# A change to a kernel

A Trainium2 kernel in raw Bass. Each change is traced through the code before it is run; then its result is given, and at the end why.

## The inputs

From the reference program:

~~~python
kernel_name = 'mk_lm_tower_d1_tok_ids768_r4_7f8bb7'
~~~

The reference program's inputs, by name, type and shape:

~~~text
x: int32 [4, 1024]
L0_tok_W: float32 [8000, 192]
L0_attn_ln_w: float32 [192]
L0_attn_ln_b: float32 [192]
L0_attn_in_proj_w: float32 [768, 192]
L0_attn_conv_w: float32 [384, 1, 4]
L0_attn_conv_b: float32 [384]
L0_attn_x_proj_w: float32 [80, 384]
L0_attn_dt_proj_w: float32 [384, 48]
L0_attn_dt_proj_b: float32 [384]
L0_attn_A_log: float32 [384, 16]
L0_attn_D_param: float32 [384]
L0_attn_out_proj_w: float32 [192, 384]
L0_ffn_ln_gamma: float32 [192]
L0_ffn_ln_beta: float32 [192]
L0_ffn_router_w: float32 [192, 8]
L0_ffn_w1: float32 [8, 192, 768]
L0_ffn_w2: float32 [8, 768, 192]
~~~

## The kernel

This version passes the check below. Parts that the changes do not touch are left out, as marked.

~~~python
from contextlib import ExitStack
import numpy as np
import concourse.bass as bass
from concourse import mybir
F32 = mybir.dt.float32
BF16 = mybir.dt.bfloat16
U32 = mybir.dt.uint32
I32 = mybir.dt.int32
ALU = mybir.AluOpType
ACT = mybir.ActivationFunctionType
AX_X = mybir.AxisListType.X
P = 128
VOCAB = 8000
D = 192
DH = D - P
DI = 384
MT = DI // P
N = 16
TAPS = 4
R = 48
BATCH, SEQ = 4, 1024
TOK = BATCH * SEQ
CH = 512
TPC = CH // P
HALVES = SEQ // CH
NCH = TOK // CH
GT = TOK // P
DFF, E = 768, 8
FT = DFF // P
EPS = 1e-5
DT0, B0, C0, XR = 0, 64, 96, 112
CG = 2
ROW_ID, ROW_W, ROW_E, ROW = D, D + 1, D + 3, D + 5
TS = 256
TT = TS // P
LIST = TOK + TS
PAD_ROW = E * LIST
NT = 40
assert (2 * TOK + E * (TS - 1)) // TS < NT and NT % 4 == 0
HALO = TAPS - 1
HS = 4
AHEAD = 3
PAST = 0x7FFFFFFF
EXP_LN = "natural_log_exp_and_others"
ORDER = ["pre CONV2", "post OUT0", "post OUT1", "pre RES0", "pre XP", "pre RES1", "pre DT0", "pre DT1",
         "post TA", "post TB", "pre DT2", "pre RES2", "post LOGITS", "early TA", "early TB", "early IN0",
         "early IN1", "early IN2", "post RANKS", "early CONV0", "early CONV1"]
USES = len(ORDER)
EARLY = [x[6:] for x in ORDER if x.startswith("early ")]
PRE = [x[4:] for x in ORDER if x.startswith("pre ")]
POST = [x[5:] for x in ORDER if x.startswith("post ")]
assert len(ORDER) == len(EARLY) + len(PRE) + len(POST)
EMPTY = ("RANKS",)
FIRST_USE = len(POST) - len(EMPTY)
FIRST_SCAN = 2 * len(EARLY) + len(PRE)
def bank_of(b, i):
    return i % 2, b * USES + i // 2
# ... lines 58 to 71 left out
def post_use(b, r, what):
    if isinstance(b, int) and 2 * b + r >= NCH - 2:
        return bank_of(0, FIRST_SCAN + (NCH - 1) * USES + (2 * b + r - NCH + 2) * len(POST) + POST.index(what))
    return bank_of(b, FIRST_SCAN + (r + 1) * USES + ORDER.index("post " + what))
def settle(eng, passed):
    eng.sem_inc(passed, 1)
def mamba_moe(nc, ids, emb, c128, ident_d, sel_d, before_d, w_in, w_x, w_dt, w_out, router_w, w1, w2,
              out, c_scratch, lists):
    with ExitStack() as ctx:
        def sb(name, shape, dt=F32, stack=ctx):
            return stack.enter_context(nc.sbuf_tensor(name, shape, dt))
        def ps(name, shape, stack=ctx):
            return stack.enter_context(nc.psum_tensor(name, shape, F32))
        def sem(name):
            return ctx.enter_context(nc.semaphore(name))
# ... lines 87 to 91 left out
            def __init__(self, name):
                self.stats = sb(f"{name}_stats", [P, TPC, 6])
                self.mv = sb(f"{name}_mv", [P, TPC, 2])
                self.var_eps = sb(f"{name}_var_eps", [P, TPC])
                self.rstd = sb(f"{name}_rstd", [P, TPC])
                self.stats_done = sem(f"{name}_stats_done")
                self.aggr_done = sem(f"{name}_aggr_done")
                self.var_ready = sem(f"{name}_var_ready")
                self.rstd_done = sem(f"{name}_rstd_done")
                self.norm_done = sem(f"{name}_norm_done")
# ... lines 102 to 114 left out
        passed = sem("passed")
# ... lines 116 to 123 left out
        def cols(width):
            nonlocal at
            v = vec[:, at:at + MT * width].rearrange("p (m k) -> p m k", m=MT)
            at += MT * width
            return v
        conv_w, conv_b, dt_b, d_par, a_log = cols(TAPS), cols(1), cols(1), cols(1), cols(N)
        def layer_norm_stats(dve, w, src, k):
            for i in range(TPC):
                last = nc.vector.bn_stats(w.stats[:, i, :], src[i])
            last.then_inc(w.stats_done, 1)
            dve.wait_ge(w.stats_done, k + 1)
            settle(dve, passed)
            for i in range(TPC):
                last = nc.vector.bn_aggr(w.mv[:, i, :], w.stats[:, i, :])
            last.then_inc(w.aggr_done, 1)
            dve.wait_ge(w.aggr_done, k + 1)
            nc.vector.tensor_scalar(w.var_eps[:, :], w.mv[:, :, 1], EPS, None, ALU.add).then_inc(w.var_ready, 1)
        def layer_norm_power(pool, w, k):
            pool.wait_ge(w.var_ready, k + 1)
            nc.gpsimd.tensor_tensor(w.rstd[:, :], w.var_eps[:, :], minus_half[:, :], ALU.pow)\
                .then_inc(w.rstd_done, 1)
        def layer_norm_apply(dve, w, src, dst, k):
            dve.wait_ge(w.rstd_done, k + 1)
            for i in range(TPC):
                last = nc.vector.tensor_scalar(dst[i], src[i], w.mv[:, i, 0:1], w.rstd[:, i:i + 1],
                                               ALU.subtract, ALU.mult)
            last.then_inc(w.norm_done, 1)
            dve.wait_ge(w.norm_done, k + 1)
        with ExitStack() as mctx:
# ... lines 153 to 181 left out
            before = sb("before", [P, P], F32, mctx)
# ... lines 183 to 257 left out
            def no(b, r):
                return b * 2 + r
            @block.sync
            def _(sp):
                sp.dma_start(ids_sb[:, :], ids).then_inc(ids_in, 16)
                for dst, src in ((vec[:, :], c128), (ident[:, :], ident_d), (sel[:, :, :], sel_d),
                                 (w_in_a[:, :], w_in[0:P, :]), (w_in_b[:, :], w_in[P:D, :]),
                                 (w_x_sb[:, :, :], w_x.rearrange("(m p) r -> p m r", p=P)),
                                 (w_dt_sb[:, :], w_dt), (before[:, :], before_d),
                                 (router_a[:, :], router_w[0:P, :]), (router_b[:, :], router_w[P:D, :]),
                                 (w_out_sb[:, :, :], w_out.rearrange("(m p) r -> p m r", p=P))):
                    sp.dma_start(dst, src).then_inc(weights_in, 16)
                def spread_c(b, r, first=False):
                    c, s = no(b, r), r % 2
                    sp.wait_ge(rows_ready, 2 * c + 2)
                    sp.dma_start(c_scratch[s], c_rows[:, :]).then_inc(c_stored, 16)
                    sp.wait_ge(c_stored, 16 * c + 16)
                    settle(sp, passed)
                    for g in range(N // CG):
                        if not (first and g < 2):
                            sp.wait_ge(hc_ready, c * N + (g - 1) * CG + 2)
                            settle(sp, passed)
                        src = c_scratch[s:s + 1, g * CG:(g + 1) * CG, :].broadcast_to([P, CG, CH])
                        sp.dma_start(c_bc[:, g % 2, :, :], src).then_inc(c_loaded[g % 2], 16)
                def store_residual(b, r):
                    c = no(b, r)
                    sp.wait_ge(residual_added, c + 1)
                    settle(sp, passed)
                    src = h_all[:, bass.ds(c * TPC, TPC), :]
                    sp.dma_start(out[bass.ds(c * CH, CH), :].rearrange("(g p) d -> p g d", p=P), src)\
                        .then_inc(stored, 16)
                spread_c(0, 0, first=True)
                with sp.Fori(0, BATCH - 1) as b:
                    spread_c(b, 1)
                    store_residual(b, 0)
                    spread_c(b, 2)
                    store_residual(b, 1)
                spread_c(BATCH - 1, 1)
                store_residual(BATCH - 1, 0)
                store_residual(BATCH - 1, 1)
                sp.wait_ge(stored, 16 * NCH)
                sp.wait_ge(pad_ready, 1)
                sp.dma_start(lists[PAD_ROW:PAD_ROW + TS, :].rearrange("(i p) d -> p i d", p=P), pad[:, :, :])\
                    .then_inc(padded, 16)
                sp.wait_ge(table_ready, 1)
                for e in range(E):
                    end = sp.value_load(count_i[0:1, e:e + 1], min_val=e * LIST, max_val=e * LIST + TOK)
                    sp.dma_start(lists[bass.ds(end, TS), :].rearrange("(i p) d -> p i d", p=P), pad[:, :, :])\
                        .then_inc(padded, 16)
                sp.wait_ge(padded, 16 * (E + 1))
            @block.gpsimd
            def _(pool):
# ... lines 310 to 322 left out
                for g in range(GT):
                    if g in (0, TPC):
                        pool.wait_ge(h_zero, 1 if g == 0 else 2)
                    if g == 2 * TPC:
                        pool.wait_ge(half_ready, 1)
                    if g >= 2 * TPC and g % 2 == 0 and (g - 2 * TPC) // 2 < 4:
                        layer_norm_power(pool, pre_norm, (g - 2 * TPC) // 2)
                    nc.gpsimd.indirect_dma_start(
                        h_all[:, g, :], None, emb, bass.IndirectOffsetOnAxis(ids_sb[:, g:g + 1].bitcast(U32), 0),
                        bounds_check=VOCAB - 1, oob_is_err=False).then_inc(gathered[min(g // TPC, 2)], 16)
                def scatter(b, r, k):
                    s, choice, i = r % 2, k // TPC, k % TPC
                    nc.gpsimd.indirect_dma_start(
                        lists, bass.IndirectOffsetOnAxis(slot[:, s, choice, i:i + 1], 0), row[:, s, i, :], None,
                        bounds_check=E * LIST - 1, oob_is_err=False).then_inc(scattered[s], 16)
                def scan_chunk(b, r, first=False, last=False):
                    c, s = no(b, r), r % 2
                    for n in range(N):
# ... lines 341 to 378 left out
            def _(act):
# ... lines 380 to 385 left out
                def evacuate(b, r, u, dst, r0=0, r1=P, **kw):
                    k, uses = pre_use(b, r, u)
                    act.wait_ge(filled[k], uses + 1)
                    func = ACT.Identity if kw else ACT.Copy
                    nc.scalar.activation(dst, work[k][r0:r1, :], func, **kw).then_inc(freed[k], 1)
                def post_norm_out(b, r):
                    for what, dst, r1, part in (("TA", xm_a, P, 0), ("TB", xm_b, DH, 1)):
                        k, uses = post_use(b, r, what)
                        act.wait_ge(filled[k], uses + 1)
                        nc.scalar.activation(dst[:, :], work[k][0:r1, :], ACT.Identity,
                                             scale=gamma[part], bias=beta[part]).then_inc(freed[k], 1)
                def router_exp(b, r):
                    act.wait_ge(soft_step, 2 * no(b, r) + 2)
                    nc.scalar.activation(prob[:, 1, :, :], prob[:, 0, :, :], ACT.Exp).then_inc(prob_exp, 1)
                def norm_out(b, r, part):
                    dst, rows = ((xn_a, P), (xn_b, DH))[part]
                    evacuate(b, r, ("TA", "TB")[part], dst[:, :], 0, rows, scale=ln_w[part], bias=ln_b[part])
                def xin_out(b, r, m):
                    if m == 0:
                        act.wait_ge(halo_ready, no(b, r) + 1)
                    evacuate(b, r, f"IN{m}", xin[:, m, HALO:HALO + CH])
                def gres_out(b, r, m):
                    evacuate(b, r, f"RES{m}", gres[:, r % 2, m, :])
                def conv_out(b, r, m):
                    evacuate(b, r, f"CONV{m}", u_sb[:, r % 2, m, :], bias=conv_b[:, m, :])
                def silus(b, r, gate_chunk):
                    k, uses = pre_use(b, r, "CONV2")
                    act.wait_ge(freed[k], uses + 2)
                    nc.scalar.activation(u_sb[:, r % 2, :, :], u_sb[:, r % 2, :, :], ACT.Silu).then_inc(silu_done, 1)
                    if gate_chunk:
                        nc.scalar.activation(gres[:, 1 - r % 2, :, :], gres[:, 1 - r % 2, :, :], ACT.Silu)\
                            .then_inc(silu_done, 1)
                    nc.scalar.preload_act_table_set(EXP_LN)
                def rows_out(b, r):
                    c = no(b, r)
                    k, uses = pre_use(b, r, "XP")
                    act.wait_ge(filled[k], uses + 1)
                    nc.scalar.activation(b_rows[:, :], work[k][B0:B0 + N, :], ACT.Copy).then_inc(rows_ready, 1)
                    if not (isinstance(c, int) and c == 0):
                        act.wait_ge(c_stored, 16 * c)
                    nc.scalar.activation(c_rows[:, :], work[k][C0:C0 + N, :], ACT.Copy).then_inc(rows_ready, 1)
                    evacuate(b, r, "XP", dt_sb[:, :], DT0, DT0 + R)
                def dt_out(b, r, m):
                    evacuate(b, r, f"DT{m}", delta[:, r % 2, m, :], bias=dt_b[:, m, :])
                def softplus_abs(b, r):
                    c, s = no(b, r), r % 2
                    for m in range(MT):
                        k, uses = pre_use(b, r, f"DT{m}")
                        act.wait_ge(freed[k], uses + 2)
                    nc.scalar.activation(du[:, s, :, :], delta[:, s, :, :], ACT.Abs).then_inc(abs_done, 1)
                def softplus_exp(b, r):
                    c, s = no(b, r), r % 2
                    act.wait_ge(abs_done, c + 1)
                    nc.scalar.activation(du[:, s, :, :], du[:, s, :, :], ACT.Exp, scale=-1.0).then_inc(exp_done, 1)
                    act.wait_ge(exp_done, c + 1)
                    nc.scalar.activation(sp_one[:, :, :], du[:, s, :, :], ACT.Copy, bias=1.0).then_inc(one_done, 1)
                def softplus_ln(b, r):
                    act.wait_ge(sp_step, 2 * no(b, r) + 1)
                    nc.scalar.activation(sp_one[:, :, :], sp_one[:, :, :], ACT.Ln).then_inc(ln_done, 1)
                def scan_chunk(b, r, first=False, last=False):
                    c, s = no(b, r), r % 2
                    act.wait_ge(delta_ready, c + 1)
# ... lines 448 to 521 left out
            def _(pe):
                pe.wait_ge(weights_in, 16 * 11)
                pe.wait_ge(diag_ready, 1)
                def claim(use):
                    k, uses = use
                    pe.wait_ge(freed[k], uses + 1)
                    return k
                def moved(b, r, u):
                    k, uses = pre_use(b, r, u)
                    pe.wait_ge(freed[k], uses + 2)
                def turn(b, r, part):
                    pe.wait_ge(pre_norm.norm_done, 2 * no(b, r) + 2)
                    u, c0, rows = (("TA", 0, P), ("TB", P, DH))[part]
                    k = claim(pre_use(b, r, u))
                    settle(pe, passed)
                    for i in range(TPC):
                        mm = nc.tensor.transpose(work[k][0:rows, i * P:(i + 1) * P],
                                                 x1[:, i, c0:c0 + rows], ident[:, :])
                    mm.then_inc(filled[k], 1)
                def project_in(b, r, u, m):
                    if u == "IN0":
                        moved(b, r, "TA")
                        moved(b, r, "TB")
                    k = claim(pre_use(b, r, u))
                    nc.tensor.matmul(work[k][:, :], w_in_a[:, m * P:(m + 1) * P], xn_a[:, :], start=True, stop=False)
                    nc.tensor.matmul(work[k][:, :], w_in_b[:, m * P:(m + 1) * P], xn_b[:, :], start=False, stop=True)\
                        .then_inc(filled[k], 1)
                def convolve(b, r, m):
                    moved(b, r, f"IN{m}")
                    k = claim(pre_use(b, r, f"CONV{m}"))
                    for tap in range(TAPS):
                        mm = nc.tensor.matmul(work[k][:, :], conv_diag[:, m, tap, :], xin[:, m, tap:tap + CH],
                                              start=(tap == 0), stop=(tap == TAPS - 1))
                    mm.then_inc(filled[k], 1)
                def project_x(b, r):
                    c = no(b, r)
                    pe.wait_ge(silu_done, 2 * c + 1)
                    k = claim(pre_use(b, r, "XP"))
                    for m in range(MT):
                        mm = nc.tensor.matmul(work[k][0:XR, :], w_x_sb[:, m, :], u_sb[:, r % 2, m, :],
                                              start=(m == 0), stop=(m == MT - 1))
                    mm.then_inc(filled[k], 1)
                def project_dt(b, r, m):
                    moved(b, r, "XP")
                    k = claim(pre_use(b, r, f"DT{m}"))
                    nc.tensor.matmul(work[k][:, :], w_dt_sb[:, m * P:(m + 1) * P], dt_sb[:, :],
                                     start=True, stop=True).then_inc(filled[k], 1)
                def post_turn(b, r):
                    pe.wait_ge(post_norm.norm_done, 2 * no(b, r) + 2)
                    for what, c0, rows in (("TA", 0, P), ("TB", P, DH)):
                        k = claim(post_use(b, r, what))
                        settle(pe, passed)
                        for i in range(TPC):
                            mm = nc.tensor.transpose(work[k][0:rows, i * P:(i + 1) * P],
                                                     row[:, r % 2, i, c0:c0 + rows], ident[:, :])
                        mm.then_inc(filled[k], 1)
                def route(b, r):
                    for what in ("TA", "TB"):
                        k, uses = post_use(b, r, what)
                        pe.wait_ge(freed[k], uses + 2)
                    k = claim(post_use(b, r, "LOGITS"))
                    for i in range(TPC):
                        for part, (xm, rt) in enumerate(((xm_a, router_a), (xm_b, router_b))):
                            mm = nc.tensor.matmul(work[k][:, i * E:(i + 1) * E], xm[:, i * P:(i + 1) * P], rt[:, :],
                                                  start=(part == 0), stop=(part == 1))
                    mm.then_inc(filled[k], 1)
                def rank(b, r):
                    pe.wait_ge(picked, no(b, r) + 1)
                    k = claim(post_use(b, r, "RANKS"))
                    both = pick[:, 2, :, :].rearrange("p i e -> p (i e)")
                    nc.tensor.matmul(work[k][:, 0:TPC * E], before[:, :], both, start=True, stop=True)
                    nc.tensor.matmul(work[k][:, TPC * E:2 * TPC * E], ones[:, :], both, start=True, stop=True)\
                        .then_inc(filled[k], 1)
                def project_out(b, r, pair):
                    pe.wait_ge(gated, no(b, r) + 1)
                    k = claim(post_use(b, r, f"OUT{pair}"))
                    for i in range(2):
                        t = (2 * pair + i) * P
                        for m in range(MT):
                            mm = nc.tensor.matmul(work[k][:, i * D:(i + 1) * D], yg[:, m, t:t + P],
                                                  w_out_sb[:, m, :], start=(m == 0), stop=(m == MT - 1))
                    mm.then_inc(filled[k], 1)
                def broadcast_b(b, r, n):
                    if n >= N:
                        r, n = r + 1, n - N
                    c = no(b, r)
                    if n == 0:
                        pe.wait_ge(parts_ready, c + 1)
                    pe.wait_ge(dbu_ready, c * N + n + 1)
                    nc.tensor.matmul(b_bc[:, :], sel[:, n, :], b_parts[:, r % 2, :], start=True, stop=True)\
                        .then_inc(b_bc_ready, 1)
                def skip(b, r):
                    c = no(b, r)
                    if not (isinstance(c, int) and c == 0):
                        pe.wait_ge(gated, c)
                    for m in range(MT):
                        nc.tensor.matmul(y_ps[:, m, :], d_diag[:, m, :], u_sb[:, r % 2, m, :], start=True, stop=False)
                def scan_chunk(b, r, first=False, last=False):
                    c = no(b, r)
                    if first:
                        for n in range(AHEAD):
                            broadcast_b(b, r, n)
                    for n in range(N):
# ... lines 625 to 628 left out
                        for m in range(MT):
                            mm = nc.tensor.matmul(y_ps[:, m, :], ident[:, :], hc[:, n % HS, m, :],
                                                  start=False, stop=(n == N - 1))
                        mm.then_inc(hc_added, 1)
                        if n > 0 and not (last and n + AHEAD >= N):
                            broadcast_b(b, r, n + AHEAD)
# ... lines 635 to 703 left out
            def _(dve):
# ... lines 705 to 731 left out
                def norm_source(b, r):
                    return [h_all[:, bass.ds((no(b, r)) * TPC + i, 1), :].rearrange("p a d -> p (a d)")
                            if not isinstance(b, int) else h_all[:, no(b, r) * TPC + i, :] for i in range(TPC)]
                def norm_stats(b, r, step):
                    layer_norm_stats(dve, pre_norm, norm_source(b, r) if step == 0 else x1_tiles, 2 * no(b, r) + step)
                def norm_apply(b, r, step):
                    if step == 0 and not (isinstance(b, int) and no(b, r) == 0):
                        pb, pr = (b, r - 1)
                        k, uses = pre_use(pb, pr, "TB")
                        dve.wait_ge(filled[k], uses + 1)
                    layer_norm_apply(dve, pre_norm, norm_source(b, r) if step == 0 else x1_tiles, x1_tiles,
                                     2 * no(b, r) + step)
                def next_halo(b, r):
                    k, uses = pre_use(b, r - 1, "CONV2")
                    dve.wait_ge(filled[k], uses + 1)
                    settle(dve, passed)
                    if r % 2:
                        nc.vector.tensor_copy(xin[:, :, 0:HALO], xin[:, :, CH:CH + HALO]).then_inc(halo_ready, 1)
                    else:
                        nc.vector.memset(xin[:, :, 0:HALO], 0.0).then_inc(halo_ready, 1)
# ... lines 752 to 767 left out
                def softplus_mid(b, r):
                    c, s = no(b, r), r % 2
                    dve.wait_ge(one_done, c + 1)
                    nc.vector.scalar_tensor_tensor(du[:, s, :, :], sp_one[:, :, :], 1.0, du[:, s, :, :],
                                                   ALU.subtract, ALU.subtract).then_inc(sp_step, 1)
                    dve.wait_ge(sp_step, 2 * c + 1)
                    nc.vector.scalar_tensor_tensor(delta[:, s, :, :], delta[:, s, :, :], 0.0, du[:, s, :, :],
                                                   ALU.max, ALU.subtract).then_inc(sp_step, 1)
                def softplus_end(b, r):
                    c, s = no(b, r), r % 2
                    dve.wait_ge(ln_done, c + 1)
                    dve.wait_ge(sp_step, 2 * c + 2)
                    nc.vector.tensor_tensor(delta[:, s, :, :], delta[:, s, :, :], sp_one[:, :, :], ALU.add)\
                        .then_inc(delta_ready, 1)
                    dve.wait_ge(delta_ready, c + 1)
                    dve.wait_ge(silu_done, 2 * c + 1)
                    nc.vector.tensor_tensor(du[:, s, :, :], delta[:, s, :, :], u_sb[:, s, :, :], ALU.mult)\
                        .then_inc(du_ready, 1)
                def post_norm_source(b, r):
                    if isinstance(b, int):
                        return [h_all[:, no(b, r) * TPC + i, :] for i in range(TPC)]
                    return [h_all[:, bass.ds(no(b, r) * TPC + i, 1), :].rearrange("p a d -> p (a d)")
                            for i in range(TPC)]
                def post_norm_first(b, r):
                    for pair in range(TPC // 2):
                        k, uses = post_use(b, r, f"OUT{pair}")
                        dve.wait_ge(freed[k], uses + 2)
                    settle(dve, passed)
                    layer_norm_stats(dve, post_norm, post_norm_source(b, r), 2 * no(b, r))
                def post_norm_mid(b, r):
                    c = no(b, r)
                    x3_tiles = [x3[:, i, :] for i in range(TPC)]
                    layer_norm_apply(dve, post_norm, post_norm_source(b, r), x3_tiles, 2 * c)
                    h = h_all[:, bass.ds(c * TPC, TPC), :]
                    nc.vector.tensor_tensor(h, h, x3[:, :, :], ALU.add).then_inc(residual_added, 1)
                    layer_norm_stats(dve, post_norm, x3_tiles, 2 * c + 1)
                def post_norm_last(b, r):
                    c, s = no(b, r), r % 2
                    if not (isinstance(c, int) and c == 0):
                        dve.wait_ge(scattered[s], 16 * 2 * TPC * (b + (r + 1) // 2))
                    layer_norm_apply(dve, post_norm, [x3[:, i, :] for i in range(TPC)],
                                     [row[:, s, i, 0:D] for i in range(TPC)], 2 * c + 1)
                def router_max(b, r):
                    c = no(b, r)
                    k, uses = post_use(b, r, "LOGITS")
                    dve.wait_ge(filled[k], uses + 1)
                    logits = work[k][:, 0:TPC * E].rearrange("p (i e) -> p i e", e=E)
                    nc.vector.tensor_reduce(col[:, 0, :], logits, AX_X, ALU.max).then_inc(soft_step, 1)
                    dve.wait_ge(soft_step, 2 * c + 1)
                    nc.vector.tensor_tensor(prob[:, 0, :, :], logits,
                                            col[:, 0, :].unsqueeze(2).broadcast_to([P, TPC, E]),
                                            ALU.subtract).then_inc(soft_step, 1)
                    dve.wait_ge(soft_step, 2 * c + 2)
                    settle(dve, freed[k])
                def choose(b, r):
                    c, s = no(b, r), r % 2
# ... lines 824 to 832 left out
                    dve.wait_ge(t, 8 * c + 3)
                    settle(dve, passed)
                    for i in range(TPC):
                        last = nc.vector.max(top[:, i, :], prob[:, 2, i, :])
                    last.then_inc(t, 1)
                    dve.wait_ge(t, 8 * c + 4)
                    settle(dve, passed)
                    for i in range(TPC):
                        last = nc.vector.max_index(top_i[:, i, :], top[:, i, :], prob[:, 2, i, :])
# ... lines 842 to 860 left out
                def find_slots(b, r):
# ... lines 862 to 874 left out
                    dve.wait_ge(rank_step, 6 * c + 5)
                    settle(dve, freed[k])
                    nc.vector.tensor_tensor(placed[:, :, :, :], pick[:, 0:2, :, :],
                                            place[:, :, :].unsqueeze(1).broadcast_to([P, 2, TPC, E]), ALU.mult)\
# ... lines 879 to 883 left out
                def gate(b, r):
                    c = no(b, r)
                    dve.wait_ge(hc_added, (c + 1) * N + HS)
                    dve.wait_ge(silu_done, 2 * c + (2 if isinstance(c, int) and c == NCH - 1 else 3))
                    nc.vector.tensor_tensor(yg[:, :, :], y_ps[:, :, :], gres[:, r % 2, :, :], ALU.mult)\
                        .then_inc(gated, 1)
                def add_out(b, r, pair):
                    k, uses = post_use(b, r, f"OUT{pair}")
                    dve.wait_ge(filled[k], uses + 1)
                    h = h_all[:, bass.ds(no(b, r) * TPC + 2 * pair, 2), :]
                    nc.vector.tensor_tensor(h, h, work[k][:, 0:2 * D].rearrange("p (a d) -> p a d", a=2),
                                            ALU.add).then_inc(freed[k], 1)
                def scan_chunk(b, r, first=False, last=False):
                    c, s = no(b, r), r % 2
                    dve.wait_ge(du_ready, c + 1)
                    if s == 1:
                        dve.wait_ge(last_saved, (b + 1) * N + 2)
                    for n in range(N):
                        q = c * N + n
                        dve.wait_ge(b_bc_ready, q + 1)
                        if not (first and n == 0):
                            dve.wait_ge(scanned, q * MT)
                        nc.vector.tensor_tensor(
# ... lines 907 to 913 left out
                        for m in range(MT):
                            dve.wait_ge(decay_ready, q * MT + m + 1)
                            init = 0.0 if s == 0 else h_last[:, m, n:n + 1]
                            nc.vector.tensor_tensor_scan(hst[:, n % 2, m, :], decay[m],
                                                         dbu[:, n % 2, m, :], init, ALU.mult, ALU.add)\
                                .then_inc(scanned, 1)
                        if not first and n == 1:
                            gate(b, r - 1)
                        if not first:
                            if n in (4, 5):
                                add_out(b, r - 1, n - 4)
# ... lines 925 to 932 left out
                            if n == 13:
                                choose(b, r - 1)
                        if not last:
                            if n == 3:
                                norm_stats(b, r + 2, 0)
# ... lines 938 to 945 left out
                            if n == 13:
                                softplus_mid(b, r + 1)
                    if not last:
                        softplus_end(b, r + 1)
                    if not first:
                        find_slots(b, r - 1)
                for k in range(2):
# ... lines 953 to 962 left out
                dve.wait_ge(gathered[2], 16 * (GT - 2 * TPC))
                scan_chunk(0, 0, first=True)
                with dve.Fori(0, BATCH - 1) as b:
                    scan_chunk(b, 1)
                    scan_chunk(b, 2)
                scan_chunk(BATCH - 1, 1, last=True)
                gate(BATCH - 1, 1)
                for pair in range(TPC // 2):
# ... lines 971 to 978 left out
                def step(instruction):
                    steps[0] += 1
                    instruction.then_inc(table_step, 1)
                    dve.wait_ge(table_step, steps[0])
# ... lines 983 to 992 left out
                step(nc.vector.scalar_tensor_tensor(
                    fit[:, :, :], tile_no[:, :].unsqueeze(2).broadcast_to([P, NT, E]), 1.0 / TS,
                    tile_end[:, :].unsqueeze(1).broadcast_to([P, NT, E]), ALU.mult, ALU.is_ge))
                step(nc.vector.tensor_reduce(te_f[:, :], fit[:, :, :], AX_X, ALU.add))
                step(nc.vector.tensor_scalar(te_i[:, :], te_f[:, :], float(E - 1), None, ALU.min))
                step(nc.vector.tensor_tensor(fit[:, :, :], te_f[:, :].unsqueeze(2).broadcast_to([P, NT, E]),
                                             expert_no[:, :].unsqueeze(1).broadcast_to([P, NT, E]), ALU.is_equal))
                step(nc.vector.tensor_tensor(fit[:, :, :], fit[:, :, :],
                                             tiles_of[:, :].unsqueeze(1).broadcast_to([P, NT, E]), ALU.mult))
                step(nc.vector.tensor_reduce(row_f[:, :], fit[:, :, :], AX_X, ALU.add))
                step(nc.vector.tensor_scalar(idle[:, :], te_f[:, :], float(E), None, ALU.is_lt))
                step(nc.vector.tensor_tensor(idle[:, :], idle[:, :], tile_no[:, :], ALU.mult))
                step(nc.vector.tensor_tensor(row_f[:, :], row_f[:, :], idle[:, :], ALU.add))
                step(nc.vector.tensor_scalar(idle[:, :], te_f[:, :], float(E), float(PAD_ROW), ALU.is_ge, ALU.mult))
                step(nc.vector.tensor_tensor(row_i[:, :], row_f[:, :], idle[:, :], ALU.add))
                nc.vector.tensor_copy(count_i[:, :], end).then_inc(table_ready, 1)
        with ExitStack() as fctx:
            xt = sb("xt", [P, 4, TT, ROW], F32, fctx)
            xt_a = sb("xt_a", [P, 2, TS], F32, fctx)
            xt_b = sb("xt_b", [DH, 2, TS], F32, fctx)
            w1_a = sb("w1_a", [P, 2, DFF], F32, fctx)
            w1_b = sb("w1_b", [DH, 2, DFF], F32, fctx)
            w2_sb = sb("w2_sb", [P, 2, FT, D], F32, fctx)
            hid = sb("hid", [P, 2, FT, TS], F32, fctx)
            share = sb("share", [P, 2, TT, 2], F32, fctx)
            gate_c = sb("gate_c", [P, 2, TT], F32, fctx)
            ys = sb("ys", [P, 2, TT, D], F32, fctx)
            tr = [ps(f"tr{k}", [P, 2 * TS], fctx) for k in range(2)]
            hp = [ps(f"hp{k}", [P, 2 * TS], fctx) for k in range(2)]
            yp = [ps(f"yp{k}", [P, 2 * TS], fctx) for k in range(2)]
            xt_in = [sem(f"xt_in{k}") for k in range(4)]
            w1_in = [sem(f"w1_in{k}") for k in range(2)]
            w2_in = [sem(f"w2_in{k}") for k in range(2)]
            turned = sem("turned")
            xt_moved = sem("xt_moved")
            hid_filled = sem("hid_filled")
            hid_silu = sem("hid_silu")
            y_filled = sem("y_filled")
            share_done = sem("share_done")
            gate_done = sem("gate_done")
            y_gated = sem("y_gated")
            y_sent = sem("y_sent")
            FP = FT // 2
            block2 = fctx.enter_context(nc.Block())
            @block2.sync
            def _(sp):
                def load_rows(q, i):
                    j = q * 4 + i
                    start = sp.value_load(row_i[0:1, bass.ds(j, 1)], min_val=0, max_val=PAD_ROW)
                    sp.dma_start(xt[:, i % 4, :, :], lists[bass.ds(start, TS), :].rearrange("(i p) d -> p i d", p=P))\
                        .then_inc(xt_in[i % 4], 16)
                def load_w1(q, i):
                    j = q * 4 + i
                    e = sp.value_load(te_i[0:1, bass.ds(j, 1)], min_val=0, max_val=E - 1)
                    e_ = bass.ds(e, 1)
                    sp.dma_start(w1_a[:, i % 2:i % 2 + 1, :], w1[e_, 0:P, :].rearrange("e d f -> d e f"))\
                        .then_inc(w1_in[i % 2], 16)
                    sp.dma_start(w1_b[:, i % 2:i % 2 + 1, :], w1[e_, P:D, :].rearrange("e d f -> d e f"))\
                        .then_inc(w1_in[i % 2], 16)
                def load_w2(q, i):
                    j = q * 4 + i
                    e = sp.value_load(te_i[0:1, bass.ds(j, 1)], min_val=0, max_val=E - 1)
                    sp.dma_start(w2_sb[:, i % 2, :, :],
                                 w2[bass.ds(e, 1), :, :].rearrange("e (f p) d -> p (e f) d", p=P))\
                        .then_inc(w2_in[i % 2], 16)
                load_rows(0, 0)
                load_w1(0, 0)
                load_rows(0, 1)
                load_rows(0, 2)
                load_w2(0, 0)
                load_w1(0, 1)
                load_w2(0, 1)
                def ahead(q, i, first=False, last=False):
                    j = q * 4 + i
                    if not (last and i > 0):
                        if not first:
                            sp.wait_ge(y_sent, j * TT * 16)
                            settle(sp, passed)
                        load_rows(q, i + 3) if i == 0 else load_rows(q + 1, i - 1)
                    if not (last and i >= 2):
                        sp.wait_ge(hid_filled, (j + 1) * FP)
                        settle(sp, passed)
                        load_w1(q, i + 2)
                        sp.wait_ge(y_filled, j + 3)
                        settle(sp, passed)
                        load_w2(q, i + 2)
                for i in range(4):
                    ahead(0, i, first=(i == 0))
                with sp.Fori(1, NT // 4 - 1) as q:
                    for i in range(4):
                        ahead(q, i)
                for i in range(4):
                    ahead(NT // 4 - 1, i, last=True)
            @block2.gpsimd
            def _(pool):
                def send(q, i):
                    j = q * 4 + i
                    for t in range(TT):
                        pool.wait_ge(y_gated, (j * TT) + t + 3)
                        if not (isinstance(j, int) and j * TT + t == 0):
                            pool.wait_ge(y_sent, (j * TT + t) * 16)
                        settle(pool, passed)
                        nc.gpsimd.indirect_dma_start(
                            out, bass.IndirectOffsetOnAxis(xt[:, i, t, ROW_ID:ROW_ID + 1].bitcast(U32), 0),
                            ys[:, i % 2, t, :], None, bounds_check=TOK - 1, oob_is_err=False,
                            compute_op=ALU.add).then_inc(y_sent, 16)
                for i in range(4):
                    send(0, i)
                with pool.Fori(1, NT // 4) as q:
                    for i in range(4):
                        send(q, i)
                pool.wait_ge(y_sent, NT * TT * 16)
            @block2.scalar
            def _(act):
                def move(q, i):
                    j = q * 4 + i
                    act.wait_ge(turned, j + 1)
                    if not (isinstance(j, int) and j < 2):
                        act.wait_ge(hid_filled, (j - 1) * FP)
                    nc.scalar.activation(xt_a[:, i % 2, :], tr[i % 2][:, 0:TS], ACT.Identity,
                                         scale=gamma[0], bias=beta[0])
                    nc.scalar.activation(xt_b[:, i % 2, :], tr[i % 2][0:DH, TS:2 * TS], ACT.Identity,
                                         scale=gamma[1], bias=beta[1]).then_inc(xt_moved, 1)
                def silu(q, i):
                    j = q * 4 + i
                    act.wait_ge(y_filled, j + 1)
                    for f in range(FP):
                        act.wait_ge(hid_filled, j * FP + f + 1)
                        nc.scalar.activation(hid[:, i % 2, 2 * f:2 * f + 2, :], hp[(i * FP + f) % 2][:, :], ACT.Silu)\
                            .then_inc(hid_silu, 1)
                move(0, 0)
                move(0, 1)
                silu(0, 0)
                move(0, 2)
                silu(0, 1)
                with act.Fori(0, NT // 4 - 1) as q:
                    for i in range(4):
                        move(q, i + 3) if i == 0 else move(q + 1, i - 1)
                        silu(q, i + 2) if i < 2 else silu(q + 1, i - 2)
                move(NT // 4 - 1, 3)
                silu(NT // 4 - 1, 2)
                silu(NT // 4 - 1, 3)
            @block2.tensor
            def _(pe):
                def turn(q, i):
                    j = q * 4 + i
                    pe.wait_ge(xt_in[i], q * 16 + 16)
                    pe.wait_ge(xt_moved, j + 1)
                    settle(pe, passed)
                    for t in range(TT):
                        nc.tensor.transpose(tr[i % 2][:, t * P:(t + 1) * P], xt[:, i, t, 0:P], ident[:, :])
                        mm = nc.tensor.transpose(tr[i % 2][0:DH, TS + t * P:TS + (t + 1) * P], xt[:, i, t, P:D],
                                                 ident[:, :])
                    mm.then_inc(turned, 1)
                def first_product(q, i):
                    j = q * 4 + i
                    pe.wait_ge(xt_moved, j + 3)
                    pe.wait_ge(w1_in[i % 2], (q * 2 + i // 2 + 1) * 32)
                    for f in range(FT):
                        if f % 2 == 0:
                            pe.wait_ge(hid_silu, j * FP + f // 2 + 1)
                        h = hp[(i * FP + f // 2) % 2][:, (f % 2) * TS:(f % 2 + 1) * TS]
                        nc.tensor.matmul(h, w1_a[:, i % 2, f * P:(f + 1) * P], xt_a[:, i % 2, :],
                                         start=True, stop=False)
                        mm = nc.tensor.matmul(h, w1_b[:, i % 2, f * P:(f + 1) * P], xt_b[:, i % 2, :],
                                              start=False, stop=True)
                        if f % 2:
                            mm.then_inc(hid_filled, 1)
                def second_product(q, i):
                    j = q * 4 + i
                    pe.wait_ge(w2_in[i % 2], (q * 2 + i // 2 + 1) * 16)
                    pe.wait_ge(hid_silu, (j + 1) * FP + 2)
                    pe.wait_ge(y_gated, j * TT + 1)
                    for t in range(TT):
                        for f in range(FT):
                            mm = nc.tensor.matmul(yp[i % 2][:, t * D:(t + 1) * D], hid[:, i % 2, f, t * P:(t + 1) * P],
                                                  w2_sb[:, i % 2, f, :], start=(f == 0), stop=(f == FT - 1))
                    mm.then_inc(y_filled, 1)
                def at_tile(stage, q, i):
                    stage(q, i) if i < 4 else stage(q + 1, i - 4)
                turn(0, 0)
                turn(0, 1)
                first_product(0, 0)
                with pe.Fori(0, NT // 4 - 1) as q:
                    for i in range(4):
                        at_tile(turn, q, i + 2)
                        at_tile(first_product, q, i + 1)
                        second_product(q, i)
                q = NT // 4 - 1
                for i in range(4):
                    if i < 2:
                        turn(q, i + 2)
                    if i < 3:
                        first_product(q, i + 1)
                    second_product(q, i)
            @block2.vector
            def _(dve):
                for reads in (xt_moved, hid_silu, y_filled, y_gated):
                    nc.vector.sem_inc(reads, 2)
                def weigh(q, i):
                    j = q * 4 + i
                    dve.wait_ge(xt_in[i], q * 16 + 16)
                    nc.vector.scalar_tensor_tensor(share[:, i % 2, :, :], xt[:, i, :, ROW_E:ROW_E + 2],
                                                   te_f[:, bass.ds(j, 1)], xt[:, i, :, ROW_W:ROW_W + 2],
                                                   ALU.is_equal, ALU.mult).then_inc(share_done, 1)
                    dve.wait_ge(share_done, j + 1)
                    nc.vector.tensor_reduce(gate_c[:, i % 2, :], share[:, i % 2, :, :], AX_X, ALU.add)\
                        .then_inc(gate_done, 1)
                    dve.wait_ge(gate_done, j + 1)
                    dve.wait_ge(y_filled, j + 3)
                    if not (isinstance(j, int) and j < 2):
                        dve.wait_ge(y_sent, (j - 1) * TT * 16)
                    for t in range(TT):
                        nc.vector.tensor_scalar(ys[:, i % 2, t, :], yp[i % 2][:, t * D:(t + 1) * D],
                                                gate_c[:, i % 2, t:t + 1], None, ALU.mult).then_inc(y_gated, 1)
                for i in range(4):
                    weigh(0, i)
                with dve.Fori(1, NT // 4) as q:
                    for i in range(4):
                        weigh(q, i)
def kernel(**inputs):
    import ml_dtypes
    import concourse.bacc as bacc
    from concourse.bass_utils import run_bass_kernel_spmd
    a = {k: np.asarray(v) for k, v in inputs.items()}
    def tiles(x, fill=P):
        x = x.reshape(x.shape[0], -1)
        return x.reshape(-1, P, x.shape[1]).transpose(1, 0, 2).reshape(P, -1)
    def halves(x):
        v = np.zeros((P, 2), np.float32)
        v[:, 0] = x[:P]
        v[:DH, 1] = x[P:]
        return v
    c128 = np.concatenate(
# ... lines 1227 to 1239 left out
    arrays = {
# ... lines 1241 to 1250 left out
        "router_w": a["L0_ffn_router_w"],
        "w1": a["L0_ffn_w1"],
        "w2": a["L0_ffn_w2"],
    }
    nc = bacc.Bacc("TRN2", target_bir_lowering=False, num_devices=1)
    fed, args = {}, []
    for name, x in arrays.items():
        fed[name] = np.ascontiguousarray(x)
        args.append(nc.dram_tensor(name, x.shape, mybir.dt.from_np(x.dtype), kind="ExternalInput").ap())
    out = nc.dram_tensor("out", (TOK, D), F32, kind="ExternalOutput").ap()
    c_scratch = nc.dram_tensor("c_scratch", (HALVES, N, CH), F32, kind="Internal").ap()
    lists = nc.dram_tensor("lists", ((E * LIST + TS), ROW), F32, kind="Internal").ap()
# ... lines 1263 to 1266 left out
~~~

## The check

Each version is built for the chip and then run in the instruction-level simulator with its race detector on. The run must end, and the outputs must be finite and agree with the reference within bounds. A version can fail by a data race, a semaphore race, a deadlock, NaN or inf, wrong values, a read of memory that it has not written, or a refusal by the build. The simulator fills memory that was never written with NaN and refuses most reads of bytes that still belong to an earlier tile. The race detector takes semaphore waits and drains, with what follows from them, as order. Queue order serves between TensorE's matmuls and transposes, except in the row-tile case below; on another engine it does not order a compute instruction's write after an earlier compute instruction's read, whatever the distance. It also counts as data races, when nothing orders them, two engines on one PSUM bank and 32-partition quadrant, reads included; two matmuls from different row tiles of one tiling mode into one bank and quadrant; and two Pool instructions in which different Q7 cores both read or both write the same 16 partitions, the cores being counted from each operand's start partition. A wait on an engine's compute instruction covers its earlier compute instructions. Most reads of SBUF or PSUM bytes last written under another tensor's name are refused, padding included.

## Change 1, to the kernel above

~~~diff
--- before.py
+++ after.py
@@ -1010,9 +1010,9 @@
             xt = sb("xt", [P, 4, TT, ROW], F32, fctx)
             xt_a = sb("xt_a", [P, 2, TS], F32, fctx)
             xt_b = sb("xt_b", [DH, 2, TS], F32, fctx)
-            w1_a = sb("w1_a", [P, 2, DFF], F32, fctx)
-            w1_b = sb("w1_b", [DH, 2, DFF], F32, fctx)
-            w2_sb = sb("w2_sb", [P, 2, FT, D], F32, fctx)
+            w1_a = sb("w1_a", [P, 4, DFF], F32, fctx)
+            w1_b = sb("w1_b", [DH, 4, DFF], F32, fctx)
+            w2_sb = sb("w2_sb", [P, 4, FT, D], F32, fctx)
             hid = sb("hid", [P, 2, FT, TS], F32, fctx)
             share = sb("share", [P, 2, TT, 2], F32, fctx)
             gate_c = sb("gate_c", [P, 2, TT], F32, fctx)
@@ -1021,8 +1021,8 @@
             hp = [ps(f"hp{k}", [P, 2 * TS], fctx) for k in range(2)]
             yp = [ps(f"yp{k}", [P, 2 * TS], fctx) for k in range(2)]
             xt_in = [sem(f"xt_in{k}") for k in range(4)]
-            w1_in = [sem(f"w1_in{k}") for k in range(2)]
-            w2_in = [sem(f"w2_in{k}") for k in range(2)]
+            w1_in = [sem(f"w1_in{k}") for k in range(4)]
+            w2_in = [sem(f"w2_in{k}") for k in range(4)]
             turned = sem("turned")
             xt_moved = sem("xt_moved")
             hid_filled = sem("hid_filled")
@@ -1045,44 +1045,32 @@
                     j = q * 4 + i
                     e = sp.value_load(te_i[0:1, bass.ds(j, 1)], min_val=0, max_val=E - 1)
                     e_ = bass.ds(e, 1)
-                    sp.dma_start(w1_a[:, i % 2:i % 2 + 1, :], w1[e_, 0:P, :].rearrange("e d f -> d e f"))\
-                        .then_inc(w1_in[i % 2], 16)
-                    sp.dma_start(w1_b[:, i % 2:i % 2 + 1, :], w1[e_, P:D, :].rearrange("e d f -> d e f"))\
-                        .then_inc(w1_in[i % 2], 16)
+                    sp.dma_start(w1_a[:, i:i + 1, :], w1[e_, 0:P, :].rearrange("e d f -> d e f"))\
+                        .then_inc(w1_in[i], 16)
+                    sp.dma_start(w1_b[:, i:i + 1, :], w1[e_, P:D, :].rearrange("e d f -> d e f"))\
+                        .then_inc(w1_in[i], 16)
                 def load_w2(q, i):
                     j = q * 4 + i
                     e = sp.value_load(te_i[0:1, bass.ds(j, 1)], min_val=0, max_val=E - 1)
-                    sp.dma_start(w2_sb[:, i % 2, :, :],
+                    sp.dma_start(w2_sb[:, i, :, :],
                                  w2[bass.ds(e, 1), :, :].rearrange("e (f p) d -> p (e f) d", p=P))\
-                        .then_inc(w2_in[i % 2], 16)
-                load_rows(0, 0)
-                load_w1(0, 0)
-                load_rows(0, 1)
-                load_rows(0, 2)
-                load_w2(0, 0)
-                load_w1(0, 1)
-                load_w2(0, 1)
-                def ahead(q, i, first=False, last=False):
+                        .then_inc(w2_in[i], 16)
+                for j in range(4):
+                    load_rows(0, j)
+                    load_w1(0, j)
+                    load_w2(0, j)
+                def ahead(q, i):
                     j = q * 4 + i
-                    if not (last and i > 0):
-                        if not first:
-                            sp.wait_ge(y_sent, j * TT * 16)
-                            settle(sp, passed)
-                        load_rows(q, i + 3) if i == 0 else load_rows(q + 1, i - 1)
-                    if not (last and i >= 2):
-                        sp.wait_ge(hid_filled, (j + 1) * FP)
-                        settle(sp, passed)
-                        load_w1(q, i + 2)
-                        sp.wait_ge(y_filled, j + 3)
-                        settle(sp, passed)
-                        load_w2(q, i + 2)
-                for i in range(4):
-                    ahead(0, i, first=(i == 0))
-                with sp.Fori(1, NT // 4 - 1) as q:
+                    sp.wait_ge(y_filled, j - 1)
+                    settle(sp, passed)
+                    load_w1(q, i)
+                    load_w2(q, i)
+                    sp.wait_ge(y_sent, (j - 3) * TT * 16)
+                    settle(sp, passed)
+                    load_rows(q, i)
+                with sp.Fori(1, NT // 4) as q:
                     for i in range(4):
                         ahead(q, i)
-                for i in range(4):
-                    ahead(NT // 4 - 1, i, last=True)
             @block2.gpsimd
             def _(pool):
                 def send(q, i):
@@ -1123,14 +1111,14 @@
                 move(0, 0)
                 move(0, 1)
                 silu(0, 0)
+                silu(0, 1)
                 move(0, 2)
-                silu(0, 1)
                 with act.Fori(0, NT // 4 - 1) as q:
                     for i in range(4):
+                        silu(q, i + 2) if i < 2 else silu(q + 1, i - 2)
                         move(q, i + 3) if i == 0 else move(q + 1, i - 1)
-                        silu(q, i + 2) if i < 2 else silu(q + 1, i - 2)
+                silu(NT // 4 - 1, 2)
                 move(NT // 4 - 1, 3)
-                silu(NT // 4 - 1, 2)
                 silu(NT // 4 - 1, 3)
             @block2.tensor
             def _(pe):
@@ -1147,26 +1135,26 @@
                 def first_product(q, i):
                     j = q * 4 + i
                     pe.wait_ge(xt_moved, j + 3)
-                    pe.wait_ge(w1_in[i % 2], (q * 2 + i // 2 + 1) * 32)
+                    pe.wait_ge(w1_in[i], (q + 1) * 32)
                     for f in range(FT):
                         if f % 2 == 0:
                             pe.wait_ge(hid_silu, j * FP + f // 2 + 1)
                         h = hp[(i * FP + f // 2) % 2][:, (f % 2) * TS:(f % 2 + 1) * TS]
-                        nc.tensor.matmul(h, w1_a[:, i % 2, f * P:(f + 1) * P], xt_a[:, i % 2, :],
+                        nc.tensor.matmul(h, w1_a[:, i, f * P:(f + 1) * P], xt_a[:, i % 2, :],
                                          start=True, stop=False)
-                        mm = nc.tensor.matmul(h, w1_b[:, i % 2, f * P:(f + 1) * P], xt_b[:, i % 2, :],
+                        mm = nc.tensor.matmul(h, w1_b[:, i, f * P:(f + 1) * P], xt_b[:, i % 2, :],
                                               start=False, stop=True)
                         if f % 2:
                             mm.then_inc(hid_filled, 1)
                 def second_product(q, i):
                     j = q * 4 + i
-                    pe.wait_ge(w2_in[i % 2], (q * 2 + i // 2 + 1) * 16)
+                    pe.wait_ge(w2_in[i], (q + 1) * 16)
                     pe.wait_ge(hid_silu, (j + 1) * FP + 2)
                     pe.wait_ge(y_gated, j * TT + 1)
                     for t in range(TT):
                         for f in range(FT):
                             mm = nc.tensor.matmul(yp[i % 2][:, t * D:(t + 1) * D], hid[:, i % 2, f, t * P:(t + 1) * P],
-                                                  w2_sb[:, i % 2, f, :], start=(f == 0), stop=(f == FT - 1))
+                                                  w2_sb[:, i, f, :], start=(f == 0), stop=(f == FT - 1))
                     mm.then_inc(y_filled, 1)
                 def at_tile(stage, q, i):
                     stage(q, i) if i < 4 else stage(q + 1, i - 4)
@@ -1175,15 +1163,15 @@
                 first_product(0, 0)
                 with pe.Fori(0, NT // 4 - 1) as q:
                     for i in range(4):
+                        at_tile(first_product, q, i + 1)
                         at_tile(turn, q, i + 2)
-                        at_tile(first_product, q, i + 1)
                         second_product(q, i)
                 q = NT // 4 - 1
                 for i in range(4):
+                    if i < 3:
+                        first_product(q, i + 1)
                     if i < 2:
                         turn(q, i + 2)
-                    if i < 3:
-                        first_product(q, i + 1)
                     second_product(q, i)
             @block2.vector
             def _(dve):
~~~

### Trace

1. The diff in order.
 - Buffers: `w1_a`, `w1_b` and `w2_sb` go from 2 slots to 4. `w1_in` and `w2_in` become lists of four semaphores.
 - SP: weight loads index slot `i` (tile j = 4q+i). The prologue loads rows, w1 and w2 for tiles 0..3. `ahead` now loads tile j itself, waiting `y_filled >= j-1` and `y_sent >= (j-3)*TT*16`. Its waits on `hid_filled` and the `first`/`last` cases go.
 - ACT: each `silu` moves ahead of the neighbouring `move`.
 - PE: `w1_in[i]` waits `(q+1)*32`, `w2_in[i]` waits `(q+1)*16`, matmuls read slot `i`, and `first_product` precedes `turn`.

2. Offsets. DVE adds 2 to `xt_moved`, `hid_silu`, `y_filled` and `y_gated`. So move j done gives `xt_moved` = j+3, second_product j gives `y_filled` = j+3, weigh j gives `y_gated` = 2j+4. Each send adds 16 to `y_sent`, so tile j sent gives (j+1)*32.

3. Can a weight load overwrite a slot still being read? Load of tile j goes into slot i, last read by tile j-4. `sp.wait_ge(y_filled, j - 1)` equals (j-4)+3, hence second_product(j-4) is complete. At j=4 the wait is 3, which is tile 0; at j=39 it is 38, which is tile 35. first_product(j-4) is earlier on PE in the same order, so the w1 reads are covered as well. The removed `hid_filled` wait is subsumed.

4. Does the rows load still follow every reader of `xt` slot i? Its readers are turn(j-4) on PE, weigh(j-4) on DVE, and the offset read of send(j-4). The wait (j-3)*32 means tiles 0..j-4 are sent: 32 at j=4, 1152 = 36*32 at j=39, that is tile 35. Send follows `y_gated` for that tile, weigh precedes it, and weigh waits `y_filled` of j-4, which is after turn(j-4) on PE. All three are ordered.

5. Are the DMA semaphores met only by the intended increments? `w1_in[i]` gets 32 per load, and PE waits 32, 64, .. 320 for q = 0..9. The load for q+1 on slot i is issued after second_product of q on that slot, which lies behind PE's own wait. Two DMAs share the 32, but only the full 32 is waited for, so both have landed. `w2_in[i]` gets 16 per load with waits 16..160, and the same argument holds. `xt_in[i]` counts q*16+16, and its next load follows both PE and DVE waits through `y_sent`. Pool waits `y_sent >= (j*TT+t)*16` before each send, so no two sends overlap in that count.

6. The initial contributions: could ACT or PE increments mix with DVE's +2? move(0) needs turned, which needs `xt_moved >= 1`, present only after DVE's addition. The first silu needs `hid_filled`, behind `hid_silu >= 1`. second_product(0) waits `y_gated >= 1`, and DVE adds to `y_filled` before `y_gated`. The reordering does not touch these chains.

7. Does the swapped order deadlock at the start? PE: turn0, turn1, fp0, fp1, turn2, sp0. ACT: move0, move1, silu0, silu1, move2. fp0 pair 2 waits `hid_silu >= 3`, i.e. one silu done; silu0 waits `y_filled >= 1`, already 2. fp1 waits `xt_moved >= 4` (move1), and its pair 2 waits 6, which is silu1's first (2+3+1). silu1 waits `y_filled >= 2`, also met. turn2 waits `xt_moved >= 3`. move2 waits turned 3 and `hid_filled >= 3`; both come. sp0 waits `hid_silu >= 5`, silu0 complete. The start runs.

8. Middle trip, tile J. PE: .. turn(J), sp(J-2), fp(J), turn(J+1), sp(J-1). ACT: silu(J-1), move(J), silu(J).
 - fp(J) needs move(J), which needs turn(J), earlier on PE, and fp(J-2).
 - move(J) sits behind silu(J-1), which needs fp(J-1) and `y_filled >= J`, sp(J-3). Both precede.
 - fp(J) pair 2 needs silu(J)'s first. That waits `y_filled >= J+1`, sp(J-2), which is before fp(J) on PE.
 - sp(J-1) needs silu(J-1) complete, and `y_gated >= 2J-1`, the first half of weigh(J-2), after sp(J-2).
 No cycle on these two queues.

9. Does SP feed them in time? turn(J) needs rows J, needing send(J-4), needing weigh(J-4) and sp(J-4), which precedes turn(J). Weigh(J-4) also waits `y_sent` for J-6, earlier still. For J=4: PE reaches turn4 after sp1; rows 4 needs tile 0 sent, which depends on sp0. Weights J come before rows J on SP and need only sp(J-4); the wait in front of them is for rows J-1, send(J-5). First_product(J) therefore gets them. No loop.

10. Last trips. SP's loop ends at q=9, j=39, so `row_i` and `te_i` indices stay below NT=40. The PE loop ends with fp36, turn37, sp35; then fp37, turn38, sp36, fp38, turn39, sp37, fp39, sp38, sp39. ACT's loop ends with silu37, move38; then silu38, move39, silu39. move39 waits `hid_filled >= 114`, fp37. silu39 waits `y_filled >= 40`, sp37, before fp39. Each tile appears once in every stage.

11. Buffers shared across the swap. `xt_a` slot j%2: move(j) waits `(j-1)*FP`, fp(j-2) done. `hid` slot: silu(j) waits sp(j-2). `tr` bank: turn(j) waits `xt_moved >= j+1`, move(j-2). `hp` pair 3J+p waits until pair 3J+p-2, the last user of its bank, is read. `yp` waits weigh. Each wait sits inside its own stage function, so moving the calls left it attached.

12. New bytes. w1 loads fill `[:, i:i+1, :]` on P and DH partitions, and w2 loads fill `[:, i, :, :]`, all FT*D. All four slots are written under these names before PE's waits pass. The DMA shapes match: 1 by 768 per partition, and 6 by 192.

13. Space. Growth is 6144 + 6144 + 9216 = 21504 bytes per partition. The phase total becomes roughly 69 KB plus outer tensors. The first phase, freed by then, holds `u_sb`, `delta`, `du`, `gres`, `hc`, `c_bc` and more beside the same outer tensors. Their declarations are left out, so no exact total forms, but room looks ample. Four extra semaphores are small against the 256 on the core, of which some are reserved.

14. Expressions. `j - 1` and `(j - 3) * TT * 16` are register forms with smallest values 3 and 32, like `(j - 1) * TT * 16` in weigh. Four trips of three value loads per iteration equal the former count.

15. Weighing. No fault was found. The riskiest access is the w1/w2 load into slot i while PE may be several tiles behind; `sp.wait_ge(y_filled, j - 1)` closes it. The next riskiest is the ACT/PE swap, closed by step 8. Residual doubt lies in the unseen allocations. The forecast is that this version passes.

Verdict before the run: it passes the check (chance of passing: 90 in 100).

### Result

The version passed the check.

## Why change 1 passed

A near version deadlocked:

~~~text
DeadlockException: Deadlock detected!
simulate(): machine quiescent with 25 timeline(s) still parked — deadlock:
  Core 0: PE waits for ACT, ACT waits for PE.
  The program has branches, so an instruction said to be still to come may never run.
  Core 0: PE is stuck at I-6343 (Matmult, kernel.py:1143): hid_silu (Sem182) is 5 and must be >= 6. ACT I-6146 (Activation, kernel.py:1109) would add 1, but comes 4 instructions after I-6141, where ACT is stuck; 20 more instructions would add to it.
  Core 0: ACT is stuck at I-6141 (EventSemaphore, just before kernel.py:110
~~~

From that version to this one:

~~~diff
--- before.py
+++ after.py
@@ -1112,12 +1112,12 @@
                 move(0, 1)
                 silu(0, 0)
+                silu(0, 1)
                 move(0, 2)
-                silu(0, 1)
                 with act.Fori(0, NT // 4 - 1) as q:
                     for i in range(4):
+                        silu(q, i + 2) if i < 2 else silu(q + 1, i - 2)
                         move(q, i + 3) if i == 0 else move(q + 1, i - 1)
-                        silu(q, i + 2) if i < 2 else silu(q + 1, i - 2)
+                silu(NT // 4 - 1, 2)
                 move(NT // 4 - 1, 3)
-                silu(NT // 4 - 1, 2)
                 silu(NT // 4 - 1, 3)
             @block2.tensor
~~~

The change puts `first_product` ahead of `turn` on PE, so it holds only if ACT makes the matching swap.

At the start PE runs first_product(1), turn(2), second_product(0). In first_product(1), `pe.wait_ge(hid_silu, j * FP + f // 2 + 1)` at f = 4 asks for 3 + 2 + 1 = 6. DVE's 2 plus silu(0)'s 3 make 5, so the sixth must come from silu(1). ACT's move(2) waits `turned` >= 3, which only turn(2) supplies, and turn(2) is now behind first_product(1). Placing `silu(0, 1)` before `move(0, 2)` supplies the sixth first. The loop and tail keep the same order.

The near version kept `move(0, 2)` before `silu(0, 1)`. Its message reports `hid_silu` at 5 needing 6 on PE, and a further increment 4 instructions beyond the one where ACT is stuck. That ACT wait is likely move(2)'s `act.wait_ge(turned, j + 1)`; its text is cut off. This cyclic wait comes from the kernel's own code and the message.

The four-slot loads hold by `sp.wait_ge(y_filled, j - 1)`, which means second_product(j-4) is done. The row loads hold by `y_sent` >= (j-3)*32.

On a chip. No chip run of this version is shown, and a pass in the simulator leaves that open.

The trace in hindsight. The forecast was right. Step 7 decided it: it found that first_product(1) needs `hid_silu` 6 from silu(1)'s first activation, the same count on which the near version stuck. Step 8 extends this to the middle tiles. One false phrase, in step 1: "each `silu` moves ahead of the neighbouring `move`". silu(0, 0) and silu(NT // 4 - 1, 3) keep their places; silus of tiles 1 to 38 move. Step 13 rested on declarations left out, with a recounted growth of 21504 bytes per partition; the pass settles that space, and the semaphore supply, suffice for the build. The counts of steps 3, 4 and 10 hold on recount.

To carry over. When two stages are swapped on one engine's queue, run the first tiles on both engines with semaphore values, and check that the partner queue issues the increment each wait needs before its own wait on the stage that was moved back.
